# A change to a kernel

A Trainium2 kernel in raw Bass. Each change is traced through the code before it is run; then its result is given, and at the end why.

## The inputs

From the reference program:

~~~python
kernel_name = 'mk_audio_tower_d1_tok_audfeat256_r4_f00f58'
~~~

The reference program's inputs, by name, type and shape:

~~~text
x: float32 [8, 4, 750]
L0_tok_W1: float32 [64, 4]
L0_tok_b1: float32 [64]
L0_tok_W2: float32 [64, 64]
L0_tok_b2: float32 [64]
L0_tok_W3: float32 [64, 4]
L0_tok_b3: float32 [64]
L0_tok_W4: float32 [64, 64]
L0_tok_b4: float32 [64]
L0_attn_wqv_w: float32 [1536, 64]
L0_attn_wqv_b: float32 [1536]
L0_attn_wk: float32 [8, 64]
L0_attn_fanin_w: float32 [64, 64]
L0_attn_fanin_b: float32 [64]
L0_ffn_Wg: float32 [8, 64]
L0_ffn_bg: float32 [8]
L0_ffn_W1: float32 [8, 256, 64]
L0_ffn_b1: float32 [8, 256]
L0_ffn_W2: float32 [8, 64, 256]
L0_ffn_b2: float32 [8, 64]
~~~

## The kernel

This version passes the check below. Parts that the changes do not touch are left out, as marked.

~~~python
import concourse.bass as bass
from concourse import mybir
from contextlib import ExitStack
F32 = mybir.dt.float32
BF16 = mybir.dt.bfloat16
ALU = mybir.AluOpType
ACT = mybir.ActivationFunctionType
AX = mybir.AxisListType
B, DIMS, L, D = 8, 4, 750, 64
TOK = B * L
ROUNDS = 8
HALF = L // 2
CH = 125
NC = TOK // CH
NH = 8
HP = NH // 2
NE, HID = 8, 256
EPS = 1e-5
HALF_NH = NH // 2
QUADS = 8
QUARTER = HALF - HALF // 2
NT = -(-QUARTER // QUADS)
# ... lines 23 to 35 stand in the diff
TC = B * HALF
EC = 500
NQC = TC // EC
NCC = TC // CH
SUB = EC // CH
NLOADS = 1 + 4 + 16 + 8 * HALF_NH + 4 * HALF_NH
NPARTS = 1 + 2 * HALF_NH
NQS, NVS = HALF_NH, 3
VCH = 120
NVC = TC // VCH
PRODUCTS = ((0, 0), (0, 1), (1, 0), (1, 1), (0, 2), (2, 0))
LOW = -3.0e38
def reversed_half(buf, b):
    a = buf[64:128, b, L - 1:L]
    return bass.AP(a.tensor, a.offset, [list(a.ap[0]), [-HALF, 2], [-1, HALF]])
def on_scalar(i, part):
    k = 2 * i + part
    return (k + 1) * ACT_NUM // ACT_DEN > k * ACT_NUM // ACT_DEN
def quads(t):
    return LQUADS if t == NT - 1 else QUADS
def merged(t):
    return True
def steps(t):
    one = [(0, 2)] if merged(t) else [(0, 0), (0, 1)]
    return one + [(i, part) for i in range(1, quads(t)) for part in range(2)]
def scalar_step(i, part):
    return part < 2 and on_scalar(i, part)
def first_step(t):
    return sum(len(steps(u)) for u in range(t))
def made_before(t, k, scalar):
    return sum(scalar_step(*step) == scalar for u in range(t) for step in steps(u)) \
        + sum(scalar_step(*step) == scalar for step in steps(t)[:k])
STEPS = first_step(NT)
TURN = -(-STEPS // RING) * RING
class Attention:
    def __init__(self, ctx, sbuf, semaphore):
        self.qx = [sbuf(ctx, f"qx{k}", [128, 2, HALF_NH, L]) for k in range(2)]
        self.xs = [sbuf(ctx, f"xs{k}", [128, 2, 2, QUARTER]) for k in range(2)]
        self.ksum = sbuf(ctx, "ksum", [128, L], BF16)
        self.vb = [sbuf(ctx, f"vb{k}", [128, NT, D]) for k in range(2)]
        self.vf = [sbuf(ctx, f"vf{k}", [128, NBLK, D]) for k in range(2)]
        self.ex = [sbuf(ctx, f"ex{k}", [128, 32 * NBLK]) for k in range(2)]
        self.ext = [sbuf(ctx, f"ext{k}", [128, NBLK, 4, GROUP, QUADS]) for k in range(2)]
        self.pair_in = [semaphore(ctx, f"pair_in{k}") for k in range(2)]
        self.xs_stored = semaphore(ctx, "xs_stored")
        self.h_stored = semaphore(ctx, "h_stored")
        self.ks_stored = semaphore(ctx, "ks_stored")
        self.q_stored = [semaphore(ctx, f"q_stored{k}") for k in range(NQS)]
        self.v_stored = [semaphore(ctx, f"v_stored{k}") for k in range(NVS)]
    def flat_ext(self, k, lo, hi):
        return self.ext[k][lo:hi, :, :, :, :].rearrange("p k h t r -> p (k h t r)")
    def load_part(self, part, queue, n, b, g, scratch_x, scratch_qk, scratch_ks, scratch_v):
        into = self.pair_in[g]
        if part == 0:
            queue.dma_start(self.ksum[0:6 * HALF_NH, :], scratch_ks[6 * HALF_NH * g:6 * HALF_NH * (g + 1),
                                                                    bass.ds(b * L, L)]).then_inc(into, 16)
            for h in range(2):
                for a in range(2):
                    p0 = 32 * (2 * h + a)
                    queue.dma_start(self.xs[g][p0:p0 + 32, 0, :, 0:QUARTER - a],
                                    scratch_x[64 * h:64 * h + 64, bass.ds(b, 1), QUARTER * a:QUARTER * a + QUARTER - a]
                                    .rearrange("(k w) o c -> w k (o c)", k=2)).then_inc(into, 16)
            for part_w in range(2):
                for dup in range(4):
                    for k in range(2):
                        row = 64 * k + PART * part_w
                        queue.dma_start(self.qx[g][32 * dup:32 * dup + 32, part_w, k:HALF_NH:2, :],
                                        scratch_qk[bass.ds(n * 2, 2), row:row + PART, :]
                                        .rearrange("o p c -> p o c")).then_inc(into, 16)
        elif part <= HALF_NH:
            j = part - 1
            head = HALF_NH * g + j
            cols = slice(NH * D + head * D, NH * D + head * D + D)
            for h in range(2):
                for a in range(2):
                    row = b * HALF + h * TC + QUARTER * a
                    p0 = 32 * j + QUADS * (2 * h + a)
                    queue.dma_start(self.vb[g][p0:p0 + QUADS, 0:NT - 1, :],
                                    scratch_v[bass.ds(row, QUADS * (NT - 1)), cols]
                                    .rearrange("(t p) d -> p t d", p=QUADS)).then_inc(into, 16)
                    queue.dma_start(self.vb[g][p0:p0 + LQUADS - a, NT - 1, :],
                                    scratch_v[bass.ds(row + QUADS * (NT - 1), LQUADS - a), cols]).then_inc(into, 16)
        else:
            j = part - 1 - HALF_NH
            head = HALF_NH * g + j
            cols = slice(head * D, head * D + D)
            for h in range(2):
                row = b * HALF + h * TC
                queue.dma_start(self.vf[g][32 * j:32 * j + 32, h * HBLK:(h + 1) * HBLK - 1, :],
                                scratch_v[bass.ds(row, 32 * (HBLK - 1)), cols]
                                .rearrange("(t p) d -> p t d", p=32)).then_inc(into, 16)
                queue.dma_start(self.vf[g][32 * j:32 * j + LBLK, (h + 1) * HBLK - 1, :],
                                scratch_v[bass.ds(row + 32 * (HBLK - 1), LBLK), cols]).then_inc(into, 16)
def build(nc, A, out):
    scratch_qk = nc.dram_tensor("scratch_qk", (B * HP, 128, L), F32, kind="Internal").ap()
    scratch_h = nc.dram_tensor("scratch_h", (128, TC), F32, kind="Internal").ap()
    scratch_ks = nc.dram_tensor("scratch_ks", (2 * NH * 3, TOK), BF16, kind="Internal").ap()
    scratch_x = nc.dram_tensor("scratch_x", (128, B, HALF), F32, kind="Internal").ap()
    scratch_v = nc.dram_tensor("scratch_v", (TOK, 2 * NH * D), F32, kind="Internal").ap()
    whole = ExitStack()
    with whole:
        def sbuf(ctx, name, shape, dt=F32):
            return ctx.enter_context(nc.sbuf_tensor(name, shape, dt))
        def psum(ctx, name, shape):
            return ctx.enter_context(nc.psum_tensor(name, shape, F32))
        def semaphore(ctx, name):
            return ctx.enter_context(nc.semaphore(name))
        oacc = sbuf(whole, "oacc", [128, 1 + B, HALF])
        window = sbuf(whole, "window", [128, 2, NH, WIN])
        ratio = sbuf(whole, "ratio", [128, NH])
        select = sbuf(whole, "select", [128, 128], BF16)
        with ExitStack() as middle:
            at = Attention(middle, sbuf, semaphore)
            phase_tokens(nc, A, sbuf, psum, semaphore, at, oacc, window, ratio, select, scratch_h, scratch_x, scratch_qk, scratch_ks, scratch_v)
            phase_attend(nc, sbuf, psum, semaphore, at, oacc, window, ratio, select, scratch_x, scratch_qk, scratch_ks, scratch_v)
        phase_feed(nc, A, out, sbuf, psum, semaphore, scratch_h, oacc)
def phase_tokens(nc, A, sbuf, psum, semaphore, at, oacc, window, ratio, select, scratch_h, scratch_x, scratch_qk, scratch_ks, scratch_v):
    with ExitStack() as ctx:
        w1b = sbuf(ctx, "w1b", [128, 2, 128])
        w2d = sbuf(ctx, "w2d", [128, D])
        w4d = sbuf(ctx, "w4d", [128, D])
        w3b = sbuf(ctx, "w3b", [7, D])
        select32 = sbuf(ctx, "select32", [128, 128])
        ht = sbuf(ctx, "ht", [128, TC])
        avg = sbuf(ctx, "avg", [128, 128])
        ident = sbuf(ctx, "ident", [128, 128])
        w32 = sbuf(ctx, "w32", [128, 3 * NH * D])
        bq = sbuf(ctx, "bq", [128, HP])
        bqw = sbuf(ctx, "bqw", [128, HP])
        bv = sbuf(ctx, "bv", [128, 2 * NH * D])
        wkc = sbuf(ctx, "wkc", [128, HP])
        wkd = sbuf(ctx, "wkd", [128, 2 * NH])
        wka = sbuf(ctx, "wka", [128, 2 * NH])
        wks = sbuf(ctx, "wks", [128, HP])
        wkr = sbuf(ctx, "wkr", [128, HP])
        wqr = sbuf(ctx, "wqr", [128, HP, 2, D])
        signs = sbuf(ctx, "signs", [128, HP, 2, 2 * NH])
        weights = semaphore(ctx, "weights")
        signs_made = semaphore(ctx, "signs_made")
        with ExitStack() as inner:
            x10 = sbuf(inner, "x10", [128, B // 2, HALF])
            x7 = at.flat_ext(0, 0, 7)[:, 0:TOK]
            state = sbuf(inner, "state", [128, B, L + 2])
            last = at.flat_ext(1, 0, 128)[:, 0:B * (L + 2)].rearrange("p (b l) -> p b l", b=B)
            ps = [psum(inner, f"ps{k}", [128, 2, 512]) for k in range(4)]
            loaded = semaphore(inner, "loaded")
            zeroed = semaphore(inner, "zeroed")
            cleared = semaphore(inner, "cleared")
            summed = semaphore(inner, "summed")
            kept_act = semaphore(inner, "kept_act")
            kept_vec = semaphore(inner, "kept_vec")
            mixed = semaphore(inner, "mixed")
            h_act = semaphore(inner, "h_act")
            h_vec = semaphore(inner, "h_vec")
            chain = semaphore(inner, "chain_a")
            NLOAD = 6
            NWB = 9
            with nc.Block() as block:
                @block.sync
                def _(sp):
                    sp.dma_start(x10[:, :, :], A["x10"].rearrange("k (b l) -> k b l", b=B // 2)).then_inc(loaded, 16)
                    sp.dma_start(w1b[:, :, :], A["w1b"].rearrange("k (s m) -> k s m", s=2)).then_inc(loaded, 16)
                    sp.dma_start(w2d[:, :], A["w2d"]).then_inc(loaded, 16)
                    sp.dma_start(w4d[:, :], A["w4d"]).then_inc(loaded, 16)
                    sp.dma_start(w3b[:, :], A["w3b"]).then_inc(loaded, 16)
                    sp.dma_start(x7[:, :], A["x7"]).then_inc(loaded, 16)
                    sp.dma_start(w32[:, :], A["wqv"]).then_inc(weights, 16)
                    sp.dma_start(wkc[:, :], A["wkc"]).then_inc(weights, 16)
                    sp.dma_start(wkd[:, :], A["wkd"]).then_inc(weights, 16)
                    sp.dma_start(bq[:, :], A["bq"]).then_inc(weights, 16)
                    sp.dma_start(select32[:, :], A["select"]).then_inc(weights, 16)
                    sp.dma_start(bv[:, :], A["bv"].partition_broadcast(128)).then_inc(weights, 16)
                    sp.dma_start(wqr[:, :, :, :], A["wqr"].rearrange("p (c a d) -> p c a d", c=HP, a=2)).then_inc(weights, 16)
                    sp.dma_start(avg[:, :], A["avg"]).then_inc(weights, 16)
                    sp.dma_start(ident[:, :], A["ident"]).then_inc(weights, 16)
                    sp.wait_ge(weights, 16 * NWB)
                @block.gpsimd
                def _(pool):
                    pool.memset(state[:, :, 0:1], 0.0).then_inc(zeroed, 1)
                    pool.memset(last[:, :, 1:2], 0.0).then_inc(zeroed, 1)
                    pool.memset(last[:, :, L:L + 1], 0.0).then_inc(zeroed, 1)
                    pool.memset(signs[:, :, :, :], 0.0).then_inc(cleared, 1)
                    pool.memset(window[:, :, :, :], 0.0).then_inc(cleared, 1)
                @block.tensor
                def _(pe):
                    pe.wait_ge(loaded, 16 * NLOAD)
                    pe.wait_ge(zeroed, 3)
                    def into(b, h, lo=0, hi=128):
                        return ps[b % 4][lo:hi, h, 0:HALF]
                    def from_input(t, p):
                        if t or p >= 2:
                            pe.wait_ge(kept_act, t * 4 + p - 1)
                            pe.wait_ge(kept_vec, t * 4 + p - 1)
                        for b in (2 * p, 2 * p + 1):
                            for h in range(2):
                                lo = 32 * (2 * (b % 2) + h)
                                mm = pe.matmul(into(b, h), w1b[lo:lo + 10, (t + 1) % 2 * (b % 2), :],
                                               x10[lo:lo + 10, p, :], start=True, stop=(t == 0))
                            if t == 0:
                                mm.then_inc(summed, 1)
                    def from_state(t, p):
                        pe.wait_ge(kept_act, t * 4 - 3 + p)
                        pe.wait_ge(kept_vec, t * 4 - 3 + p)
                        for turn in range(2):
                            for b in (2 * p, 2 * p + 1):
                                for lo in (0, 64):
                                    h = turn ^ (lo // 64)
                                    to = lo if b % 2 == 0 else 64 - lo
                                    mm = pe.matmul(into(b, h, to, to + 64), w2d[lo:lo + 64, :],
                                                   state[lo:lo + 64, b, h * HALF:(h + 1) * HALF],
# ... lines 246 to 260 left out
                    for b in range(B):
                        for h in range(2):
                            pe.matmul(ps[b // 2][64 * h:64 * h + 64, b % 2, 0:HALF], w4d[:, :],
                                      last[:, b, 1 + h * HALF:1 + (h + 1) * HALF], start=True, stop=False)
                    for b in range(B):
                        for h in range(2):
                            mm = pe.matmul(ps[b // 2][64 * h:64 * h + 64, b % 2, 0:HALF], w3b[:, :],
                                           x7[:, b * L + h * HALF:b * L + (h + 1) * HALF], start=False, stop=True)
                        mm.then_inc(mixed, 1)
                def two(buf, lo, p0=0, p1=128):
                    return lambda b: buf[p0:p1, b, lo:lo + L].rearrange("p (h c) -> p h c", h=2)
                @block.scalar
                def _(act):
# ... lines 274 to 281 left out
                    for b in range(0, B, 2):
                        act.wait_ge(summed, (ROUNDS - 1) * B + b + 1)
                        act.activation(two(last, 2, 0, 64)(b), ps[b % 4][0:64, :, 0:HALF], ACT.Relu)
                        act.activation(reversed_half(last, b), ps[b % 4][64:128, :, 0:HALF],
# ... lines 286 to 290 left out
                def _(vec):
# ... lines 292 to 306 left out
                    for b in range(1, B, 2):
                        vec.wait_ge(summed, (ROUNDS - 1) * B + b + 1)
                        vec.tensor_scalar(two(last, 2, 0, 64)(b), ps[b % 4][0:64, :, 0:HALF], 0.0, None, ALU.max)
                        vec.tensor_scalar(reversed_half(last, b), ps[b % 4][64:128, :, 0:HALF], 0.0, None,
                                          ALU.max).then_inc(kept_vec, 1)
                    vec.wait_ge(weights, 16 * NWB)
                    vec.wait_ge(cleared, 2)
                    vec.tensor_copy(select[:, :], select32[:, :])
                    vec.tensor_scalar(wks[:, :], wkc[:, :], 0.0, -2.0, ALU.is_lt, ALU.mult)
                    link(vec.tensor_scalar(wka[:, :], wkd[:, :], -1.0, None, ALU.mult))
                    vec.tensor_scalar(wks[:, :], wks[:, :], 1.0, None, ALU.add)
                    link(vec.tensor_tensor(wka[:, :], wka[:, :], wkd[:, :], ALU.max))
                    vec.tensor_tensor(wkr[:, :], wkc[:, :], wks[:, :], ALU.mult)
                    link(vec.tensor_scalar(wka[:, :], wka[:, :], TINY, None, ALU.max))
                    for a in range(2):
                        diag = signs[:, :, a, :]
                        for p in range(HP):
                            for k in range(4):
                                head, lo = 2 * p + k // 2, PART * k
                                at_k = 2 * HALF_NH * (head // HALF_NH) + HALF_NH * (k % 2) + head % HALF_NH
                                vec.tensor_copy(diag[lo:lo + PART, p, at_k:at_k + 1], wks[lo:lo + PART, p:p + 1])
                    for k in range(4):
                        vec.tensor_copy(window[32 * k:32 * k + 32, :, :, QUADS - 1 + QUADS * k],
                                        wka[32 * k:32 * k + 32, :].rearrange("p (a n) -> p a n", a=2))
                    link(vec.reciprocal(ratio[:, :], wka[:, NH:2 * NH]))
                    vec.tensor_tensor(ratio[:, :], ratio[:, :], wka[:, 0:NH], ALU.mult)
                    link(vec.tensor_scalar(wkr[:, :], wkr[:, :], TINY, None, ALU.max))
                    link(vec.reciprocal(wkr[:, :], wkr[:, :]))
                    link(vec.tensor_tensor(wkr[:, :], wkr[:, :], wks[:, :], ALU.mult))
                    vec.tensor_tensor(bqw[:, :], bq[:, :], wkr[:, :], ALU.mult).then_inc(signs_made, 1)
                    for b in range(1, B, 2):
                        vec.wait_ge(mixed, b + 1)
                        vec.tensor_scalar(ht[:, b * HALF:(b + 1) * HALF], ps[b // 2][:, 1, 0:HALF], 0.0, None,
                                          ALU.max).then_inc(h_vec, 1)
        with ExitStack() as inner:
            cen = sbuf(inner, "cen", [128, TC])
            sq = sbuf(inner, "sq", [128, TC])
            std = sbuf(inner, "std", [CH, NCC, 2])
            rstd = sbuf(inner, "rstd", [CH, NCC, 2])
            eps = sbuf(inner, "eps", [128, 1])
            hsum = sbuf(inner, "hsum", [128, 2])
            xt = oacc[:, 1:, :].rearrange("p b l -> p (b l)")
            hx = at.flat_ext(1, 0, 128)[:, 0:TC]
            h_made = semaphore(inner, "h_made")
            wqs = sbuf(inner, "wqs", [128, 2, 2 * NH])
            bqs = sbuf(inner, "bqs", [4 * NH, 1])
            ks32 = cen[0:4 * NH, :]
            kparts = [sq[0:4 * NH, k * TC // 2:(k + 1) * TC // 2].bitcast(BF16) for k in range(2)]
            kparts.append(cen[64:64 + 4 * NH, 0:TC // 2].bitcast(BF16))
            qs = [at.qx[1][:, 0, k, :] for k in range(NQS)]
            vs = [at.flat_ext(0, 0, VCH)[:, k * 2048:(k + 1) * 2048].rearrange("p (h c) -> p h c", h=2) for k in range(NVS)]
            pq = psum(inner, "pq", [128, 2, 512])
            pv = [psum(inner, f"pv{k}", [128, 2, 512]) for k in range(2)]
            px = psum(inner, "px", [128, 512])
            py = psum(inner, "py", [128, 512])
            mean_sum = semaphore(inner, "mean_sum")
            var_sum = semaphore(inner, "var_sum")
            cen_made = semaphore(inner, "cen_made")
            sq_made = semaphore(inner, "sq_made")
            std_made = semaphore(inner, "std_made")
            rstd_made = semaphore(inner, "rstd_made")
            spread_made = semaphore(inner, "spread_made")
            eps_set = semaphore(inner, "eps_set")
            x_made = semaphore(inner, "x_made")
            signed = semaphore(inner, "signed")
            signed_kept = semaphore(inner, "signed_kept")
            zero_set = semaphore(inner, "zero_set")
            ks_sum = semaphore(inner, "ks_sum")
            ks_kept = semaphore(inner, "ks_kept")
            part = semaphore(inner, "part")
            q_sum = semaphore(inner, "q_sum")
            q_made = semaphore(inner, "q_made")
            v_sum = semaphore(inner, "v_sum")
            v_made = semaphore(inner, "v_made")
            prepared = semaphore(inner, "prepared")
            xs_stored, ks_stored, q_stored, v_stored = at.xs_stored, at.ks_stored, at.q_stored, at.v_stored
            def on_act(c):
                return c % 6 == 5
            def cols(c):
                return slice(c * EC, (c + 1) * EC)
            def queries_of(k):
                c = (k * VCH + VCH - 1) // EC
                lo, hi = c * EC // HALF * HP, (c + 1) * EC // HALF * HP
                mine = [i for i in range(NVC) if (i * VCH + VCH - 1) // EC == c]
                at_k = k - mine[0]
                return range(lo + at_k * (hi - lo) // len(mine), lo + (at_k + 1) * (hi - lo) // len(mine))
            def bank(c):
                return (px, py)[c % 2]
            NSTEP = 3 * (NQC - 1)
            rows_v = scratch_v.rearrange("(h c p) d -> c p h d", h=2, p=VCH)
            rows_ks = scratch_ks.rearrange("(h k) (b a t) -> k a h b t", k=3, b=B, a=2)
            with nc.Block() as block:
                @block.sync
                def _(sp):
                    for c in range(NVC):
                        if not on_act(c):
                            sp.wait_ge(v_made, 2 * c + 2)
                            sp.dma_start(rows_v[c], vs[c % NVS]).then_inc(v_stored[c % NVS], 16)
                        if c == 11:
                            sp.wait_ge(x_made, NQC)
# ... lines 407 to 414 left out
                    sp.dma_start(scratch_h, hx).then_inc(at.h_stored, 16)
# ... lines 416 to 418 left out
                def _(pe):
# ... lines 420 to 459 left out
                    def v(k):
                        pe.wait_ge(x_made, -(-(k + 1) * VCH // EC))
                        for f in range(2):
                            if k:
                                pe.wait_ge(v_made, 2 * k - 1 + f)
                            for h in range(2):
                                mm = pe.matmul(pv[f][0:VCH, h, :], xt[64 * h:64 * h + 64, k * VCH:(k + 1) * VCH],
# ... lines 467 to 488 left out
                def _(pool):
# ... lines 490 to 493 left out
                    pool.memset(at.ksum[:, :], 0.0)
                    pool.memset(at.xs[0][:, :, :, :], 0.0)
                    pool.memset(at.vb[0][:, NT - 1, :], 0.0)
                    pool.memset(at.vf[0][:, HBLK - 1, :], 0.0)
                    pool.memset(at.vf[0][:, NBLK - 1, :], 0.0).then_inc(prepared, 1)
                    pool.memset(at.xs[1][:, :, :, :], 0.0)
                    pool.memset(at.vb[1][:, :, :], 0.0)
                    pool.memset(at.vf[1][:, :, :], 0.0)
                    pool.memset(at.ex[0][:, :], 0.0)
                    pool.memset(at.ex[1][:, :], 0.0)
                    pool.memset(at.flat_ext(1, 0, 128)[:, TC:], 0.0)
# ... lines 505 to 518 left out
                def _(act):
# ... lines 520 to 545 left out
                    def store_v(k):
                        act.wait_ge(v_made, 2 * k + 2)
                        act.dma_start(rows_v[k], vs[k % NVS]).then_inc(v_stored[k % NVS], 16)
                    def first_pair(part):
                        if part == 0:
# ... lines 551 to 555 left out
                            for k in range(NVS):
                                act.wait_ge(v_stored[k], 16 * len(range(k, -(-HALF // VCH), NVS)))
                        at.load_part(part, act, 0, 0, 0, scratch_x, scratch_qk, scratch_ks, scratch_v)
# ... lines 559 to 576 left out
                def _(vec):
# ... lines 578 to 589 left out
                    def v(k):
                        if k >= NVS:
                            vec.wait_ge(v_stored[k % NVS], 16 * (k // NVS))
                        for f in range(2):
                            vec.wait_ge(v_sum, 2 * k + f + 1)
                            vec.tensor_tensor(vs[k % NVS][:, :, f * 512:(f + 1) * 512], pv[f][0:VCH, :, :],
                                              bv[0:VCH, f * 512:(f + 1) * 512].unsqueeze(1).to_broadcast([VCH, 2, 512]),
# ... lines 597 to 604 left out
def phase_attend(nc, sbuf, psum, semaphore, at, oacc, window, ratio, select, scratch_x, scratch_qk, scratch_ks, scratch_v):
    with ExitStack() as ctx:
        ring = sbuf(ctx, "ring", [128, RING, HALF_NH, L])
        qx, xs, ksum, vb, vf, ex, ext = at.qx, at.xs, at.ksum, at.vb, at.vf, at.ex, at.ext
        pair_in = at.pair_in
        zsum = sbuf(ctx, "zsum", [128, 2])
        rz = sbuf(ctx, "rz", [128, 2])
        kx = sbuf(ctx, "kx", [128, 2, NT])
# ... lines 613 to 625 left out
        ex_made = semaphore(ctx, "ex_made")
# ... lines 627 to 630 left out
        group_done = semaphore(ctx, "group_done")
        o_kept = semaphore(ctx, "o_kept")
        NPAIR = 2 * B
        NA = made_before(NT - 1, STEPS, True)
        NV = STEPS - NA
        NM = sum(merged(t) for t in range(NT))
# ... lines 637 to 647 left out
        with nc.Block() as block:
            @block.sync
            def _(sp):
                sp.sem_inc(group_done, NG)
                sp.sem_inc(ex_made, 1)
                sp.sem_inc(a_made, 1)
                sp.sem_inc(o_kept, 1)
                for k in range(NQS):
                    sp.wait_ge(at.q_stored[k], 16 * len(range(k, B * HP, NQS)))
                for k in range(NVS):
                    sp.wait_ge(at.v_stored[k], 16 * len(range(k, NVC, NVS)))
                sp.wait_ge(at.h_stored, 16)
                def load(n, b, g):
                    sp.wait_ge(group_done, n * NG + 1)
                    sp.sem_inc(turn_c, 1)
                    for part in range(NPARTS):
                        at.load_part(part, sp, n, b, g, scratch_x, scratch_qk, scratch_ks, scratch_v)
# ... lines 665 to 668 left out
                sp.wait_ge(group_done, NPAIR * NG + 1)
                sp.sem_inc(pair_in[0], 16 * NLOADS)
            @block.tensor
            def _(pe):
# ... lines 673 to 681 left out
                def forward(T, g, q, part, parts):
                    if part == 0:
                        pe.wait_ge(ext_made, T + 2)
                    lo = q * GROUP * QUADS
                    cols = min(GROUP * QUADS, QUARTER - lo)
                    buf = ext[(NG * g + q) % 2]
                    for k in range(part * NBLK // parts, (part + 1) * NBLK // parts):
                        for u in range(4):
                            h, w0 = u // 2, 32 * (u % 2)
                            mm = pe.matmul(acc[g][32 * u:32 * u + 32, 0:COLS].rearrange("p (a c) -> p a c", a=2)[:, :, lo:lo + cols],
                                           vf[g][:, k, w0:w0 + 32],
                                           buf[:, k, 2 * h:2 * h + 2, :, :].rearrange("p a t r -> p a (t r)")[:, :, 0:cols],
                                           start=False, stop=(q == NG - 1 and k == NBLK - 1), skip_group_check=True)
                    if part == parts - 1:
                        mm.then_inc(group_done, 1)
                def sums(g, b):
# ... lines 698 to 702 left out
                    for j in range(HALF_NH):
                        for part in range(2):
                            mm = pe.matmul(kept[32 * j:32 * j + 32, 0, KX:KX + NT],
                                           window[:, part, HALF_NH * g + j, QUADS - 1:QUADS + 31],
                                           xs[g][:, 0, part, 0:QUARTER:QUADS], start=(part == 0), stop=(part == 1),
                                           skip_group_check=True)
                    mm.then_inc(sums_made, 1)
                def tile(n, g, t, b):
                    T = n * NT + t
                    bank = sc[t % 2]
                    pe.wait_ge(bank_set, T + 1)
                    if t == NT - 1:
                        pe.wait_ge(bank_set, (n + 1) * NT)
                        sums(1 - g, b + g)
                    for i, (quad, part) in enumerate(steps(t)):
# ... lines 718 to 721 left out
                        slot = (first_step(t) + i) % RING
                        for h in range(2):
                            for j in range(HALF_NH):
                                mm = pe.matmul(bank[32 * j:32 * j + 32, h, 0:HALF],
                                               window[:, min(part, 1), HALF_NH * g + j, QUADS - 1 - quad:QUADS + 31 - quad],
                                               ring[:, slot, j, h * HALF:(h + 1) * HALF],
                                               start=False, stop=(i == rows(t) - 1), skip_group_check=True)
                        mm.then_inc(ring_free, 1 if t < NT - 1 or i < rows(t) - 1 else 1 + TURN - STEPS)
                        if i == BACK_AT:
                            if t >= 2:
                                back(T - 2, g, t - 2, b)
                            else:
                                back(T - 2, 1 - g, NT - 2 + t, b)
                        if i == FORWARD_AT and t % GROUP:
                            if t >= GROUP:
                                forward(n * NT + (t // GROUP * GROUP - 1), g, t // GROUP - 1, t % GROUP - 1, GROUP - 1)
                            else:
                                forward(n * NT - 1, 1 - g, NG - 1, t % GROUP - 1, GROUP - 1)
                pe.matmul(acc[1][:, 0:HALF], zero[:, 0:128], zero[:, 0:HALF], start=True, stop=False, skip_group_check=True)
                pe.matmul(acc[1][:, HALF:COLS], zero[:, 0:128], zero[:, 0:COLS - HALF], start=True, stop=False, skip_group_check=True)
                for h in range(2):
                    mm = pe.matmul(sc[1][:, h, 0:HALF], zero[:, 0:128], zero[:, 0:HALF], start=True, stop=True)
                mm.then_inc(ring_free, RING)
                sums(0, 0)
                with pe.Fori(0, B) as b:
                    for g in range(2):
                        for t in range(NT):
                            tile(b * 2 + g, g, t, b)
                back(NPAIR * NT - 2, 1, NT - 2, B)
                back(NPAIR * NT - 1, 1, NT - 1, B)
                forward(NPAIR * NT - 1, 1, NG - 1, 0, 1)
            @block.scalar
            def _(act):
                def finish(par, done):
                    act.wait_ge(ring_free, done)
                    act.activation(ex[par][:, :].rearrange("p (h c) -> p h c", h=2)[:, :, 0:HALF], sc[par][:, :, 0:HALF],
                                   ACT.Exp, scale=-2.0 / D ** 0.5,
                                   accum_out=zsum[:, par:par + 1]).then_inc(ex_made, 1)
                def pair(b, g):
                    n = b * 2 + g
                    act.wait_ge(pair_in[g], b * (16 * NLOADS) + 16 * NLOADS)
                    act.mul(xs[g][:, 1, :, :], xs[g][:, 0, :, :], -0.5).then_inc(halves_made, 1)
                    act.wait_ge(halves_made, n + 1)
                    for t in range(NT):
                        for i, (quad, part) in enumerate(steps(t)):
                            k = first_step(t) + i
                            c = QUADS * t + quad
                            if scalar_step(quad, part):
                                act.wait_ge(ring_free, n * TURN + (k + 1))
                                act.activation(flat(ring[:, k % RING, :, :]), flat(qx[g][:, part, :, :]), ACT.Abs,
                                               bias=xs[g][:, 1, part, c:c + 1], scale=0.5).then_inc(made_act, 1)
                            if due(EXP_AT, i, t):
                                finish((t + 1) % 2, n * TURN + (first_step(t) + RING))
                with act.Fori(0, B) as b:
                    pair(b, 0)
                    pair(b, 1)
                act.wait_ge(ring_free, NPAIR * TURN + RING)
                finish((NT - 1) % 2, NPAIR * TURN + RING)
            @block.vector
            def _(vec):
                def key_sums(pairs, g):
                    vec.wait_ge(sums_made, pairs)
                    vec.tensor_scalar(kx[:, g, :], kept[:, 0, KX:KX + NT], -0.5, None, ALU.mult).then_inc(kx_made, 1)
                def fill(pairs, g, t, done):
                    par = t % 2
                    vec.wait_ge(kx_made, pairs)
                    vec.wait_ge(ex_made, done)
                    if merged(t):
                        vec.tensor_scalar(sc[par][:, :, 0:HALF], kept[:, :, 0:HALF], kx[:, g, t:t + 1], None,
                                          ALU.add).then_inc(bank_set, 1)
                    else:
                        vec.tensor_copy(sc[par][:, :, 0:HALF], kept[:, :, 0:HALF]).then_inc(bank_set, 1)
                def both(n, g, t):
                    slot = first_step(t) % RING
                    c = QUADS * t
                    for j in range(HALF_NH):
                        vec.tensor_scalar(ring[:, slot, j, :], qx[g][:, 0, j, :], xs[g][:, 0, 0, c:c + 1],
                                          ratio[:, HALF_NH * g + j:HALF_NH * g + j + 1], ALU.max, ALU.mult).then_inc(low_made, 1)
                    vec.wait_ge(low_made, n * (HALF_NH * NM) + HALF_NH * (merges_before(t) + 1))
                    vec.scalar_tensor_tensor(flat(ring[:, slot, :, :]), flat(qx[g][:, 1, :, :]), xs[g][:, 0, 1, c:c + 1],
                                             flat(ring[:, slot, :, :]), ALU.max, ALU.add).then_inc(made_vec, 1)
                def add_one(T, par):
                    vec.wait_ge(ex_made, T + 3)
                    vec.tensor_scalar(rz[:, par:par + 1], zsum[:, par:par + 1], 1.0, None, ALU.add).then_inc(z_made, 1)
                def invert(T, par):
                    vec.wait_ge(z_made, T + 2)
                    vec.reciprocal(rz[:, par:par + 1], rz[:, par:par + 1]).then_inc(rz_made, 1)
                def scale(T, par):
                    vec.wait_ge(rz_made, T + 2)
                    vec.tensor_scalar(ex[par][:, :], ex[par][:, :], rz[:, par:par + 1], None,
                                      ALU.mult).then_inc(a_made, 1)
                def turn(T, n, g, t):
                    vec.wait_ge(a_made, T + 3)
                    if t == 0 and g == 0:
                        for k in range(NVS):
                            vec.wait_ge(at.v_stored[k], 16 * len(range(k, NVC, NVS)))
# ... lines 818 to 828 stand in the diff
                    else:
                        vec.tensor_tensor(mine, mine, acc[g][:, 0:HALF], ALU.add).then_inc(o_kept, 1)
                def pair(b, g):
                    n = b * 2 + g
                    vec.wait_ge(pair_in[g], b * (16 * NLOADS) + 16 * NLOADS)
                    vec.wait_ge(halves_made, n + 1)
                    for t in range(NT):
                        T = n * NT + (t - 1)
                        par = (t + 1) % 2
                        for i, (quad, part) in enumerate(steps(t)):
                            k = first_step(t) + i
                            c = QUADS * t + quad
                            if not scalar_step(quad, part):
                                vec.wait_ge(ring_free, n * TURN + (k + 1))
                            if part == 2:
                                both(n, g, t)
                            elif not scalar_step(quad, part):
                                vec.tensor_scalar(flat(ring[:, k % RING, :, :]), flat(qx[g][:, part, :, :]),
                                                  xs[g][:, 0, part, c:c + 1], xs[g][:, 1, part, c:c + 1],
                                                  ALU.max, ALU.add).then_inc(made_vec, 1)
                            if due(FILL_AT, i, t):
                                if t == NT - 1:
                                    key_sums(n + 2, 1 - g)
                                    fill(n + 2, 1 - g, 0, n * NT + (t + 2))
                                else:
                                    fill(n + 1, g, t + 1, n * NT + (t + 2))
                            if due(Z_AT, i, t):
                                add_one(T, par)
                            if due(RZ_AT, i, t):
                                invert(T, par)
                            if due(A_AT, i, t):
                                scale(T, par)
                            if due(EXT_AT, i, t):
                                if t:
                                    turn(T, n, g, t - 1)
                                else:
                                    turn(T, n, 1 - g, NT - 1)
                            if t == GROUP and due(KEEP_AT, i, t):
                                keep(n, 1 - g, b + g)
                key_sums(1, 0)
                fill(1, 0, 0, 1)
                with vec.Fori(0, B) as b:
                    pair(b, 0)
                    pair(b, 1)
                T = NPAIR * NT - 1
                add_one(T, 1)
                invert(T, 1)
                scale(T, 1)
                turn(T, NPAIR, 1, NT - 1)
                keep(NPAIR, 1, B)
def phase_feed(nc, A, out, sbuf, psum, semaphore, scratch_h, oacc):
    with ExitStack() as ctx:
        h2 = sbuf(ctx, "h2", [128, TC])
        hx = sbuf(ctx, "hx", [128, TC])
        h_in = semaphore(ctx, "h_in")
        xt = sbuf(ctx, "xt_d", [128, TC])
        sg = sbuf(ctx, "sg", [128, TC])
        cp = sbuf(ctx, "cp", [128, TC], BF16)
        w1t = sbuf(ctx, "w1t", [128, 2 * NE * 128])
        b1c = sbuf(ctx, "b1c", [128, 2 * NE])
        w2t = sbuf(ctx, "w2t", [128, NE, 2, D])
        b2c = sbuf(ctx, "b2c", [128, NE])
        pick32 = sbuf(ctx, "pick32", [128, NE, 128])
        pick = sbuf(ctx, "pick", [128, NE, 128], BF16)
        ident = sbuf(ctx, "ident_d", [128, 128])
        fant = sbuf(ctx, "fant", [128, 128])
        fbc = sbuf(ctx, "fbc", [128, 1])
        avg = sbuf(ctx, "avg_d", [128, 128])
        eps = sbuf(ctx, "eps_d", [128, 1])
        hsum = sbuf(ctx, "hsum_d", [128, 2])
        wgt = sbuf(ctx, "wgt", [128, 2 * NE])
        bg = sbuf(ctx, "bg", [CH, NE])
        first_of = sbuf(ctx, "first_of", [CH, NE])
        cen = sbuf(ctx, "cen_d", [128, EC])
        sq = sbuf(ctx, "sq_d", [128, EC])
        crest = sbuf(ctx, "crest", [2 * NE, EC])
        std = sbuf(ctx, "std_d", [CH, SUB, 2])
        rstd = sbuf(ctx, "rstd_d", [CH, SUB, 2])
        gs, ga, gb, gc, gex, comb = (sbuf(ctx, name, [CH, SUB, 2, NE]) for name in ("gs", "ga", "gb", "gc", "gex", "comb"))
        gtop, gnext, gpick = (sbuf(ctx, name, [CH, 2 * SUB]) for name in ("gtop", "gnext", "gpick"))
        hid = [sbuf(ctx, f"hid{k}", [128, 2, 2, EC]) for k in range(2)]
        cb = [sbuf(ctx, f"cb{k}", [128, EC]) for k in range(2)]
        part = [sbuf(ctx, f"part{k}", [128, EC]) for k in range(2)]
        acc = [sbuf(ctx, f"sum{k}", [128, EC]) for k in range(2)]
        res = [sbuf(ctx, f"res{k}", [CH, SUB, 2, D]) for k in range(2)]
        pu = [psum(ctx, f"pu{k}", [128, 2, 512]) for k in range(2)]
        pd = psum(ctx, "pd", [128, 512])
        pc = psum(ctx, "pc", [128, 512])
        px = psum(ctx, "px_d", [128, 512])
        py = psum(ctx, "py_d", [128, 512])
# ... lines 919 to 1275 left out
def arrange(inputs):
# ... lines 1277 to 1279 left out
    xf = g["x"].transpose(1, 0, 2).reshape(DIMS, TOK)
    xr = g["x"][:, :, ::-1].transpose(1, 0, 2).reshape(DIMS, TOK)
    ones = np.ones((3, TOK), f)
# ... lines 1283 to 1289 left out
    for k in range(4):
        w1b[32 * k:32 * k + 10, 0] = straight
        w1b[32 * k:32 * k + 10, 1] = np.roll(straight, D, axis=1)
        for p in range(B // 2):
            x10[32 * k:32 * k + 10, p] = both[:, p * 2 * L + k * HALF:p * 2 * L + (k + 1) * HALF]
    w, bias, wk = g["L0_attn_wqv_w"], g["L0_attn_wqv_b"], g["L0_attn_wk"]
    select = np.zeros((128, 128), f)
    for p in range(128):
        for part in range(2):
            if not on_scalar(p % QUADS, part):
                lo = 3 * (HALF_NH * part + p // 32)
                select[lo:lo + 3, p] = -0.5
# ... lines 1302 to 1313 left out
    return {
        "x10": x10.reshape(128, B // 2 * HALF), "x7": np.concatenate([xf, ones]),
# ... lines 1316 to 1329 left out
def kernel(**inputs):
# ... lines 1331 to 1339 left out
    out = nc.dram_tensor("out_h", (B, L, D), F32, kind="ExternalOutput").ap()
# ... lines 1341 to 1343 left out
~~~

## The check

Each version is built for the chip and then run in the instruction-level simulator with its race detector on. The run must end, and the outputs must be finite and agree with the reference within bounds. A version can fail by a data race, a semaphore race, a deadlock, NaN or inf, wrong values, a read of memory that it has not written, or a refusal by the build. The simulator fills memory that was never written with NaN and refuses most reads of bytes that still belong to an earlier tile.

## Change 1, to the kernel above

~~~diff
--- before.py
+++ after.py
@@ -23,13 +23,13 @@
 LQUADS = QUARTER - QUADS * (NT - 1)
 PART = D // 2
 COLS = 2 * QUARTER
-GROUP = 8
+GROUP = 6
 NG = NT // GROUP
 HBLK = -(-HALF // 32)
 HPAD = 32 * HBLK
 NBLK = 2 * HBLK
 LBLK = HALF - 32 * (HBLK - 1)
-RING = 5
+RING = 6
 ACT_NUM, ACT_DEN = 7, 16
 WIN = 32 + QUADS - 1
 TINY = 2.0 ** -60
@@ -818,11 +818,11 @@
                     if t == NT - 1 and g == 1:
                         vec.wait_ge(at.h_stored, 16)
                     if t % GROUP == 0:
-                        vec.wait_ge(group_done, n * NG + (t // GROUP + 3))
+                        vec.wait_ge(group_done, n * NG + (t // GROUP + NG))
                     vec.transpose(ext[(NG * g + t // GROUP) % 2][:, :, :, t % GROUP, :],
                                   ex[t % 2][:, :]).then_inc(ext_made, 1)
                 def keep(n, g, slot):
-                    vec.wait_ge(group_done, n * NG + 4)
+                    vec.wait_ge(group_done, n * NG + (NG + 1))
                     mine = oacc[:, bass.ds(slot, 1), :].rearrange("p o c -> p (o c)")
                     if g == 0:
                         vec.tensor_copy(mine, acc[g][:, 0:HALF]).then_inc(o_kept, 1)
~~~

### Trace

1. Hunks, in order.
 - Hunk 1: `GROUP` 8→6. It sets `NG`, the shape of `ext`, `flat_ext`, and the `forward` and `turn` indices. `RING` 5→6 sets the shape of `ring`, the slots, `TURN` and the `ring_free` counts.
 - Hunk 2: the `turn` wait on `group_done` adds `NG` instead of 3; the `keep` wait adds `NG + 1` instead of 4.

2. Sizes. L=750, HALF=375, QUARTER=375-187=188, NT=24, LQUADS=4. HBLK=12 and NBLK=24. NG=24//6=4 (it was 3), and 4*6=24 covers NT exactly. HALF_NH=4. `ring` grows by 4*750*4 = 12000 bytes per partition. Each `ext` was 24*4*8*8 = 6144 floats and is now 24*4*6*8 = 4608, so the pair shrinks by 12288 bytes. Net change in the attend phase is -288 bytes, so space closes.

3. `ring_free`. STEPS = 23*15+7 = 352, and TURN = 59*6 = 354. The last step increments by 1+354-352 = 3. The start is `mm.then_inc(ring_free, RING)`, that is 6, and step k of pair n waits for n*354+k+1. Step 6, slot 0, needs 7, which is the first consumption. Each pair restarts at slot 0, and 354 is a multiple of 6. For pair 1, step 0 waits for 355: 6 plus 349 units of pair 0, so steps 0..348. Slot 0 was last used by step 348 (348=58*6). This closes on `TURN = -(-STEPS // RING) * RING`.

4. `group_done`. SP adds NG=4. Does `turn` wait for a forward that comes later? At n=0, q=0 it needs 4, which is present. At q=1 (written in tile 7) it needs 5. The PE's first `forward`, for the earlier pair's last group, spans t=1..5 and its part 4 raises the count to 5. At q=2 it needs 6, given at t=11; q=3 needs 7, given at t=17. Pair 1, q=0 needs 8, given at t=23. No cycle shows here.
 That wait also covers buffer reuse: group G goes to `ext[G % 2]`, last read by group G-2, whose forward is the increment counted. With g=1, (4+q)%2 still alternates after q=3.

5. `keep`: n*4+5 at n=0 needs one forward, the dummy one, finished at t=5, before t==GROUP=6. The final `keep` needs 16*4+5 = 69: 4 initial, 64 from the loop, 1 from the trailing `forward`. This closes. `load` waits for n*NG+1, which is generic in NG.

6. `forward` parts: GROUP-1=5 gives k bounds 0,4,9,14,19,24. Columns: lo=0,48,96,144, with cols 48,48,48,44, total 188. The view `p (a t r)` has 48 columns, so 0:44 fits. `turn` indexes t%6 in an axis of 6; its 32*NBLK=768 input elements match 24*4*8 = 768 output elements. This closes.

7. `ext` is also borrowed by name. `flat_ext` flattens `[lo:hi, :, :, :, :]` to `(k h t r)`, which is now 4608 columns. Does every borrower fit?
 - `x7 = at.flat_ext(0, 0, 7)[:, 0:TOK]`: TOK=6000 > 4608. It fitted in 6144. The DMA `sp.dma_start(x7[:, :], A["x7"])` brings 6000 columns, and the matmul at b=7, h=1 reads columns 5625..5999.
 - `last = at.flat_ext(1, 0, 128)[:, 0:B * (L + 2)]`: 8*752=6016 > 4608. If the slice were cut to 4608, `b=B` would give 576 per b, and `last[:, :, L:L + 1]` at 750 would still lie outside.
 - `vs`: `[:, k * 2048:(k + 1) * 2048]` with NVS=3; k=2 spans 4096..6143, past 4608.
 - `hx` takes TC=3000 and fits; the memset of `[:, TC:]` covers 3000..4607 and fits.
 No printed line sizes these views any other way, so the suspicion stands: three views run past the tensor's row.

8. Consequence. The Trainium skill's SBUF page states that an access past the end of a row runs on in the same partition into whatever is allocated after it. Here it would be 1392 floats for `x7`, into the neighbouring allocation. A bounds check on the slice stops earlier, at the `x7` line, the first such slice in `phase_tokens`. If the slice silently clamped, the 4608-wide destination would not match the 6000-wide source of the DMA. None of these readings gives a correct run.

9. Weighing. The group and ring counters close. The deciding fault is certain on every schedule: `x7`, then `last`, then `vs[2]` exceed the shrunken `ext`. It is met first, while the first phase is being formed. Forecast: an out-of-bounds access. A plain builder refusal over the shape is the nearest alternative.

Verdict before the run: it reads memory that it has not written, or goes out of bounds (chance of passing: 2 in 100).

### Result

The version was refused by the build.

~~~text
IndexError: slice (Some(0), Some(6000), None) for dimension 1 is out of range [0, 4608] for [7, 4608]
  line 1341, in kernel: build(nc, aps, out)
  line 149, in build: phase_tokens(nc, A, sbuf, psum, semaphore, at, oacc, window, ratio, select, scratch_h, scratch_x, scratch_qk, scratch_ks, scratch_v)
  line 177, in phase_tokens: x7 = at.flat_ext(0, 0, 7)[:, 0:TOK]
~~~

## Trying a fix

Step 7 already found this: `GROUP = 6` cuts the row of `ext` to the message's 4608, while `x7` slices to `TOK`, 6000, on its 7 partitions. The same slip stands at `last` (6016) and `vs[2]` (up to 6144). Restoring the old size would cost 12288 bytes beside the larger `ring`, so each borrower needs room elsewhere.

~~~diff
--- before.py
+++ after.py
@@ -76,5 +76,8 @@
         self.vf = [sbuf(ctx, f"vf{k}", [128, NBLK, D]) for k in range(2)]
         self.ex = [sbuf(ctx, f"ex{k}", [128, 32 * NBLK]) for k in range(2)]
-        self.ext = [sbuf(ctx, f"ext{k}", [128, NBLK, 4, GROUP, QUADS]) for k in range(2)]
+        size = NBLK * 4 * GROUP * QUADS
+        self.ext_both = sbuf(ctx, "ext_both", [128, 2 * size])
+        self.ext = [self.ext_both[:, k * size:(k + 1) * size]
+                    .rearrange("p (k h t r) -> p k h t r", k=NBLK, h=4, t=GROUP) for k in range(2)]
         self.pair_in = [semaphore(ctx, f"pair_in{k}") for k in range(2)]
         self.xs_stored = semaphore(ctx, "xs_stored")
@@ -175,7 +178,7 @@
         with ExitStack() as inner:
             x10 = sbuf(inner, "x10", [128, B // 2, HALF])
-            x7 = at.flat_ext(0, 0, 7)[:, 0:TOK]
+            x7 = at.qx[0][0:7, :, :, :].rearrange("p k h l -> p (k h l)")
             state = sbuf(inner, "state", [128, B, L + 2])
-            last = at.flat_ext(1, 0, 128)[:, 0:B * (L + 2)].rearrange("p (b l) -> p b l", b=B)
+            last = at.ext_both[:, 0:B * (L + 2)].rearrange("p (b l) -> p b l", b=B)
             ps = [psum(inner, f"ps{k}", [128, 2, 512]) for k in range(4)]
             loaded = semaphore(inner, "loaded")
@@ -355,5 +358,7 @@
             kparts.append(cen[64:64 + 4 * NH, 0:TC // 2].bitcast(BF16))
             qs = [at.qx[1][:, 0, k, :] for k in range(NQS)]
-            vs = [at.flat_ext(0, 0, VCH)[:, k * 2048:(k + 1) * 2048].rearrange("p (h c) -> p h c", h=2) for k in range(NVS)]
+            v_rooms = [at.flat_ext(0, 0, VCH)[:, k * 2048:(k + 1) * 2048] for k in range(NVS - 1)]
+            v_rooms.append(at.qx[1][0:VCH, 1, :, :].rearrange("p h l -> p (h l)")[:, 0:2048])
+            vs = [room.rearrange("p (h c) -> p h c", h=2) for room in v_rooms]
             pq = psum(inner, "pq", [128, 2, 512])
             pv = [psum(inner, f"pv{k}", [128, 2, 512]) for k in range(2)]
~~~

`qx[0]` holds exactly 6000 columns for `x7`; the joined `ext_both` has 9216 for `last`; `vs[2]` takes 2048 of the 3000 in the half of `qx[1]` that `qs` leaves free. SP waits for every `v_stored` before it loads `qx[1]`. `hx` keeps its place, and no bytes are added. The risks are a left-out use of `qx` in the first phase, and a group or ring fault in left-out lines that the refusal hid. Chance of passing: 77 in 100.

The patched version failed with a semaphore race.

~~~text
SemaphoreRace: DVE (I-13075) waits for semaphore $154 ex_made >= 1, which can be met by SP (I-1745) (incremented it to 1) and also by Activation (I-11662) (incremented it to 2): on hardware the wait may pass after either.
~~~

### A second try, on top of the first

The first fault is gone: the build accepts the new homes, and a second fault that the refusal hid now shows. In `fill(1, 0, 0, 1)` DVE waits for `ex_made` >= 1, meant to count SP's `sp.sem_inc(ex_made, 1)`. Activation's first `finish` waits only for `ring_free` >= `RING`, which PE's opening increment supplies. Activation's first steps in tile 0 sit at positions 1, 3, 5, 8. With `RING = 5`, position 5 waited for 6, so for a step consumed after `bank_set`, hence after DVE's wait; `RING = 6` grants 6 at the start. The first exponential, likely placed after position 5 and before 8, is then ordered after neither SP's increment nor DVE's wait. A repair can give that order without the ring depth: Activation can wait for the first `bank_set`, which that same `fill` increments.

~~~diff
--- before.py
+++ after.py
@@ -778,4 +778,5 @@
                             if due(EXP_AT, i, t):
                                 finish((t + 1) % 2, n * TURN + (first_step(t) + RING))
+                act.wait_ge(bank_set, 1)
                 with act.Fori(0, B) as b:
                     pair(b, 0)
~~~

The first `bank_set` increment follows DVE's `ex_made` wait, so every exponential now comes after it. The second `fill` needs `ex_made` >= 2, which Activation raises after its new wait, so no uncounted `bank_set` increment races. The first `fill` needs `sums(0, 0)` from PE and SP's increment, neither of which should need Activation's loop; its left-out waits are the deadlock risk. Another order that rested on a ring of 5 may remain. Chance of passing: 77 in 100.

The patched version passed the check.

The run confirms that the longer borrowers fit and that the `ex_made` race is gone; the patched version was not run on a chip. It cures both faults, keeping `GROUP = 6` and `RING = 6`. The wait orders more than the race needs: Activation's first `halves_made` product and ring steps now follow the first `fill`. A narrower place, not tried, would be before the first `finish`. `EXP_AT` and `due` stand in left-out lines. If they do not follow `RING`, the pass with `RING = 5` puts the first exponential at position 5 or later, and the race with `RING = 6` puts it before position 8. The runs show that the order was missing and is now there; they do not show that a chip would give wrong values without it.

## Why change 1 failed

Two rules decide this case. The first comes from the message: a slice must lie inside the dimension it cuts, so a view that borrows a buffer has to be sized against the new row. At `GROUP = 8` each `ext` row had 24·4·8·8 = 6144 elements, which covered the three borrowers that no longer fit; `hx`, with 3000, fits either row.

The second comes from the first try's run. An increment that a wait for at least a count did not count is safe when it is ordered after that wait, or after the increments that the wait counted. A counter whose sum is right can still race where neither order holds. Before the change a smaller opening grant on `ring_free` supplied it: Activation could not pass position 5 of tile 0 until PE had consumed a step. `RING = 6` widened the grant by one and took that order away.

On a chip. The build refuses this version, so no program exists and nothing reaches a chip.

The trace in hindsight. Step 7 found the fault that stopped the build, with the right three views and sizes. Step 9 is wrong: "Forecast: an out-of-bounds access. A plain builder refusal over the shape is the nearest alternative." Step 8 had already written that a bounds check "stops earlier, at the `x7` line, the first such slice in `phase_tokens`", which is what happened. Step 9 then ranked an access above it without asking whether any access could be reached. In the printed code, `TOK` and the row length are Python constants, and the slice is taken while `build` forms the view, before the DMA that would use it is issued. Step 8's spill of 1392 floats into a neighbour therefore described no event of this version.

Step 3 recounted `ring_free` rightly, and step 9's "The group and ring counters close" holds for the counts, but it settles nothing about other semaphores. The trace did not ask which other semaphores drew their order from the opening grant of `RING`, and `ex_made`, with an opening increment from SP and later ones from Activation, did.

Step 5 closed `load` only as "generic in NG"; the count bears it out: 4 initial plus 4(n−1)+1 forwards gives `n * NG + 1`. Step 6 misnames its view: the code forms `p a (t r)`, whose last axis has the 48 columns, while a `p (a t r)` row would have 96; its conclusion that `0:44` fits stands.

To carry over. When a constant in a buffer's shape shrinks, recompute every view that borrows the buffer against lengths that do not follow that constant. When the slice bounds are fixed in Python, forecast the refusal while the view is formed, ahead of any access through it. When a ring deepens, its opening grant lets the producers run further ahead: check each semaphore that two engines increment for an order that rested on the old depth, even where all the counts close.
